# A change to a kernel

A Trainium2 kernel in raw Bass. Each change is traced through the code before it is run; then its result is given, and at the end why.

## The inputs

The reference program's inputs, by name, type and shape:

~~~text
x: float32 [32, 512, 512]
cond_1024: float32 [32, 512]
mask_BxS_bk0: bool [32, 512]
L0_cond_ada_w: float32 [512, 1536]
L0_cond_ada_b: float32 [1536]
L0_cond_ssm_w1: float32 [512, 512]
L0_cond_ssm_b1: float32 [512]
L0_cond_ssm_w2: float32 [512, 512]
L0_cond_ssm_b2: float32 [512]
L0_cond_bwd_w1: float32 [512, 512]
L0_cond_bwd_b1: float32 [512]
L0_cond_bwd_w2: float32 [512, 512]
L0_cond_bwd_b2: float32 [512]
L0_cond_ffada_w: float32 [512, 1536]
L0_cond_ffada_b: float32 [1536]
L0_cond_ff_w1: float32 [512, 1024]
L0_cond_ff_b1: float32 [1024]
L0_cond_ff_w2: float32 [1024, 512]
L0_cond_ff_b2: float32 [512]
~~~

## The kernel

This version passes the check below. Parts that the changes do not touch are left out, as marked.

~~~python
from contextlib import ExitStack
import concourse.bass as bass
from concourse import mybir
F32 = mybir.dt.float32
BF16 = mybir.dt.bfloat16
F32R = mybir.dt.float32r
U32 = mybir.dt.uint32
I32 = mybir.dt.int32
U8 = mybir.dt.uint8
ALU = mybir.AluOpType
ACT = mybir.ActivationFunctionType
AX = mybir.AxisListType
P = 128
EPS = 1e-6
DMA = 16
FREE = 1
def build(nc, x, cond, mask, ada_w, ada_b, ssm_w1, ssm_b1, ssm_w2, ssm_b2, bwd_w1, bwd_b1, bwd_w2, bwd_b2,
          ffada_w, ffada_b, ff_w1, ff_b1, ff_w2, ff_b2, out):
    B, S, D = x.shape
    T = B * S
    K = D // P
    J = S // P
    HID = ff_w1.shape[1]
    M = HID // P
    C = T // P
    HALF = M // 2
    FEW = 8
    assert HID == 2 * D and S == D and J == K and J * B == P == C and T < 1 << 23 and FEW < C // J
    NONE = float(8 * T)
    TURN_AFTER = [2, 3, 4, 5]
    ctx = ExitStack()
    with ctx:
        def sb(name, shape, dt=F32):
            return ctx.enter_context(nc.sbuf_tensor(name, shape, dt))
        def sem(name):
            return ctx.enter_context(nc.semaphore(name))
        w1_hi = sb("w1_hi", [P, K, HID], F32R)
        w1_lo = sb("w1_lo", [P, K, HID], F32R)
        w2_hi = sb("w2_hi", [P, M, D], F32R)
        w2_lo = sb("w2_lo", [P, M, D], F32R)
        h_hi = sb("h_hi", [P, M, S], F32R)
        h_lo = sb("h_lo", [P, M, S], F32R)
        y_hi = sb("y_hi", [P, K, S], F32R)
        y_lo = sb("y_lo", [P, K, S], F32R)
        full = sb("full", [P, 4, S])
        xhat = sb("xhat", [P, J, D])
        stage = sb("stage", [P, 3, K, D])
        raw_w2 = [stage[:, 0, :, :], stage[:, 1, :, :]]
        raw_ff_w2 = [stage[:, 2, :, :], stage[:, 0, :, :]]
        stage_raw = stage[:, 0:2, :, :].rearrange("p c k d -> p (c k d)")
        region = sb("region", [P, 24, 512])
        xg = region[:, 0:4, :]
        tab_ln = region[:, 4:12, :].rearrange("p (j t) d -> p j (t d)", j=J)
        tab_out = region[:, 12:20, :].rearrange("p (j t) d -> p j (t d)", j=J)
        xr = region[:, 20:24, :]
        x_sb = [region[:, 0:4, :], region[:, 4:8, :]]
        gate_sb = [region[:, 8:10, :], region[:, 10:12, :]]
        o_sb = [region[:, 12:16, :], region[:, 16:20, :]]
        cond_sb = region[0:B, 4, :]
        silu_sb = region[0:B, 5, :]
        b2_bwd = region[0:B, 6, :]
        rows_ln = region[0:B, 8:10, :]
        rows_out = full[0:B, 2:4, :]
        raw_w1 = region[:, 12:20, :]
        rows_b = region[0:B, 20:22, :]
        shift_scale_b = full[0:B, 0:2, :]
        siluT = region[:, 22, 0:K * B].rearrange("p (k b) -> p k b", k=K)
        diff = region[:, 23, 0:P]
        halves = region[:, 23, P:3 * P].bitcast(BF16)
        before = halves[:, 0:P]
        totals_before = halves[:, P:2 * P]
        ident = sb("ident", [P, P])[:, :]
        upto = sb("upto", [P, P], BF16)
        ones = sb("ones", [P, P], BF16)
        mask_bf = sb("mask_bf", [P, C], BF16)
        totals = sb("totals", [P, P], BF16)
        total = sb("total", [P, 1])
        finder = sb("finder", [P, P])
        col_no = sb("col_no", [P, 1])
        col_bits = sb("col_bits", [P, 3], U32)
        edges = sb("edges", [P, 2])
        slot_no = sb("slot_no", [P, S])
        slots = sb("slots", [P, J])
        place = sb("place", [P, J])
        mod_b = sb("mod_b", [P, B + 1, 2, K])
        mod_cur = sb("mod_cur", [P, 2, 2, K])
        b1_a = sb("b1_a", [P, M])
        b1_b = sb("b1_b", [P, M])
        mod_bias = sb("mod_bias", [P, 2, K])
        tok_no = sb("tok_no", [P, C + J], U32)
        row_no = sb("row_no", [P, C + J], U32)
        over_no = sb("over_no", [P, C + J], U32)
        idx_ln = sb("idx_ln", [P, 2, J], U32)
        idx_out = sb("idx_out", [P, 2, J], U32)
        idx_over = sb("idx_over", [P, J], U32)
        mask_u8 = sb("mask_u8", [P, C], U8)
        stats = sb("stats", [P, J, 6])
        mean_var = sb("mean_var", [P, J, 2])
        var_eps = sb("var_eps", [P, J])
# ... lines 100 to 102 left out
        runs = sb("runs", [1, 4], I32)
        is_none = full[:, 1, 0:C]
        ps_o = [ctx.enter_context(nc.psum_tensor(f"ps_o{j}", [P, 512], F32)) for j in range(J)]
        ps_h = [ctx.enter_context(nc.psum_tensor(f"ps_h{i}", [P, 512], F32)) for i in range(2)]
        ps_x = [ctx.enter_context(nc.psum_tensor(f"ps_x{i}", [P, 512], F32)) for i in range(2)]
        compact = nc.dram_tensor("compact_rows", [T + S, D], F32).ap()
        table_ln = nc.dram_tensor("table_ln", [B, 2 * D], F32).ap()
        table_out = nc.dram_tensor("table_out", [B, 2 * D], F32).ap()
        table_b = nc.dram_tensor("table_b", [B, 2 * D], F32).ap()
# ... lines 112 to 114 left out
        compact_blocks = compact.rearrange("(i j p) d -> i p j d", p=P, j=J)
        mask_in, cond_in, bias_in, b1_in = sem("mask_in"), sem("cond_in"), sem("bias_in"), sem("b1_in")
        ada_in = [sem(f"ada_in{i}") for i in range(6)]
        raw_w1_in, raw_w2_in = sem("raw_w1_in"), [sem("raw_w2_in0"), sem("raw_w2_in1")]
        ff_w1_in, ff_w2_in = sem("ff_w1_in"), [sem("ff_w2_in0"), sem("ff_w2_in1")]
        consts_set, zeros_set, ident_ready = sem("consts_set"), sem("zeros_set"), sem("ident_ready")
        silu_done, cond_turned, siluT_ready = sem("silu_done"), sem("cond_turned"), sem("siluT_ready")
        ada_done = sem("ada_done")
        dve_step = sem("dve_step")
        mask_ready, totals_ps, totals_ready, ranks_ps = (
            sem("mask_ready"), sem("totals_ps"), sem("totals_ready"), sem("ranks_ps"))
        slot_cols, places_ps, places_read = sem("slot_cols"), sem("places_ps"), sem("places_read")
        runs_ready, tab_asked = sem("runs_ready"), sem("tab_asked")
        rows_a_ready, rows_b_ready = sem("rows_a_ready"), sem("rows_b_ready")
        table_ln_out, table_out_out, table_b_out = sem("table_ln_out"), sem("table_out_out"), sem("table_b_out")
        mod_turned, mod_ready = sem("mod_turned"), sem("mod_ready")
        w1_hi_ready, w1_lo_ready = sem("w1_hi_ready"), sem("w1_lo_ready")
        w2_hi_ready, w2_lo_ready = sem("w2_hi_ready"), sem("w2_lo_ready")
        gated = sem("gated")
# ... lines 134 to 149 left out
        a_idx_ln, a_idx_out = sem("a_idx_ln"), sem("a_idx_out")
        a_x_in, a_tab_in = sem("a_x_in"), sem("a_tab_in")
        a_res_in = sem("a_res_in")
        a_scaled, a_biased = sem("a_scaled"), sem("a_biased")
# ... lines 154 to 156 left out
        b_idx_over, b_over_in = sem("b_idx_over"), sem("b_over_in")
        b_mod_cur, b_based = sem("b_mod_cur"), sem("b_based")
# ... lines 159 to 161 left out
        def thirds(w):
            return w.rearrange("(k p) (c n) -> c p k n", p=P, c=3)
        def wait_alone(eng, semaphore, value):
            eng.wait_ge(semaphore, value)
            eng.sem_inc(waited, 1)
        def flat(ap):
            return ap.rearrange("p k n -> p (k n)")
        def halves_of(w2):
            return [flat(w2[:, K * c:K * c + K, :]) for c in range(2)]
        def runs_of(eng):
            eng.wait_ge(runs_ready, 1)
            return eng.value_load(runs[0:1, 0:1], min_val=2, max_val=C // J - 1)
        @block.sync
        def _(sp):
# ... lines 176 to 184 left out
            def to_rows(vec):
                return vec.rearrange("(o w d) -> o w d", o=1, d=D).to_broadcast([B, vec.shape[0] // D, D])
            sp.dma_start(rows_ln[:, 0:1, :], to_rows(ada_b[D:2 * D])).then_inc(bias_in, DMA)
            sp.dma_start(rows_ln[:, 1:2, :], to_rows(ada_b[0:D])).then_inc(bias_in, DMA)
# ... lines 189 to 196 left out
            def load_ffada(c):
                sp.wait_ge(ada_done, c + 1)
                sp.dma_start(stage[:, c, :, :], thirds(ffada_w)[c]).then_inc(ada_in[3 + c], DMA)
            sp.wait_ge(rows_a_ready, 1)
# ... lines 201 to 204 left out
            with nc.allow_non_contiguous_dma(reason="single biases"):
                sp.dma_start(b1_a[:, 0:HALF], ssm_b1.rearrange("(m p) -> p m", p=P)).then_inc(b1_in, DMA)
                sp.dma_start(b1_a[:, HALF:M], bwd_b1.rearrange("(m p) -> p m", p=P)).then_inc(b1_in, DMA)
                sp.dma_start(b1_b[:, :], ff_b1.rearrange("(m p) -> p m", p=P)).then_inc(b1_in, DMA)
                sp.dma_start(mod_bias[:, :, :], ffada_b[0:2 * D].rearrange("(t k p) -> p t k", p=P, k=K)
                             ).then_inc(b1_in, DMA)
            sp.wait_ge(tab_asked, 1)
            load_ffada(1)
            for c, w2 in enumerate((ssm_w2, bwd_w2)):
                sp.wait_ge(ada_done, 4 + c)
                sp.dma_start(stage[:, c, :, :], w2.rearrange("(m p) n -> p m n", p=P)).then_inc(raw_w2_in[c], DMA)
            load_ffada(2)
            sp.wait_ge(rows_b_ready, 3)
            sp.dma_start(table_b.rearrange("b (t d) -> b t d", t=2), rows_b).then_inc(table_b_out, DMA)
            sp.wait_ge(w2_hi_ready, 2)
# ... lines 220 to 222 left out
            def load_ff_w2(c):
                sp.dma_start(raw_ff_w2[c], ff_w2.rearrange("(c m p) n -> c p m n", c=2, p=P)[c]
                             ).then_inc(ff_w2_in[c], DMA)
# ... lines 226 to 233 left out
            def load_row(s, u):
                sp.dma_start(x_sb[u], x_tiles[bass.ds(s, 1)].rearrange("o p j d -> (o p) j d")
                             ).then_inc(b_x_in[u], DMA)
                sp.dma_start(gate_sb[u], table_b[bass.ds(s, 1), :].rearrange("o (t d) -> o t d", t=2)
                             .to_broadcast([P, 2, D])).then_inc(b_gate_in[u], DMA)
            def store_new(i):
                sp.wait_ge(a.out_ready, J * i + J)
                sp.dma_start(compact_blocks[bass.ds(i, 1)].rearrange("o p j d -> (o p) j d"), xr
                             ).then_inc(a_stored, DMA)
            with sp.Fori(0, end - 1) as i:
                store_new(i)
            sp.wait_ge(table_b_out, DMA)
            sp.wait_ge(a.xhat_ready, J * end + J)
            load_row(0, 0)
            store_new(end - 1)
            load_row(1, 1)
            sp.wait_ge(w1_hi_ready, K + K // 2)
            sp.wait_ge(w1_lo_ready, K + K // 2)
            load_ff_w2(1)
            store_new(end)
            def store_row(s, u):
                sp.wait_ge(b.out_ready, J * s + J)
                sp.dma_start(out_tiles[bass.ds(s, 1)].rearrange("o p j d -> (o p) j d"), o_sb[u]
                             ).then_inc(b_stored[u], DMA)
# ... lines 258 to 268 left out
        def _(pool):
            def count_up(to, pattern, base, per_partition):
                nc.gpsimd.iota(to, pattern=pattern, base=base, channel_multiplier=per_partition,
                               allow_small_or_imprecise_dtypes=True).then_inc(consts_set, 1)
            count_up(diff, [[1, P]], 0, -1)
            nc.gpsimd.memset(ident, 0.0).then_inc(zeros_set, 1)
            count_up(col_no[:, :], [[0, 1]], 0, 1)
            count_up(slot_no[:, :], [[1, S]], 0, 0)
# ... lines 277 to 281 left out
            def power(pipe, t):
                pool.wait_ge(pipe.var_ready, t + 1)
                nc.gpsimd.tensor_tensor(out=rstd[:, :], in0=var_eps[:, :], in1=minus_half[:, :],
                                        op=ALU.pow).then_inc(pipe.rstd_ready, 1)
            def gather(to, table, index, done):
                nc.gpsimd.indirect_dma_start(out=to, out_offset=None, in_=table,
                                             in_offset=bass.IndirectOffsetOnAxis(ap=index, axis=0)).then_inc(done, DMA)
            def gather_x(t):
                wait_alone(pool, a_idx_ln, t + 1)
                for j in range(J):
                    gather(xg[:, j, :], x_rows, idx_ln[:, 0, j:j + 1], a_x_in)
            def gather_modulation():
                for j in range(J):
                    gather(tab_ln[:, j, :], table_ln, idx_ln[:, 1, j:j + 1], a_tab_in)
            def gather_residual(i):
                wait_alone(pool, a_idx_out, i + 1)
                for j in range(J):
                    gather(tab_out[:, j, :], table_out, idx_out[:, 1, j:j + 1], a_res_in)
                wait_alone(pool, a_stored, DMA * i + DMA)
                for j in range(J):
                    gather(xr[:, j, :], x_rows, idx_out[:, 0, j:j + 1], a_res_in)
# ... lines 303 to 309 left out
            def low_w2(raw, halves):
                for c in range(2):
                    pool.wait_ge(w2_hi_ready, halves + c + 1)
                    nc.gpsimd.tensor_tensor(halves_of(w2_lo)[c], flat(raw[c]), halves_of(w2_hi)[c].bitcast(F32),
                                            ALU.subtract).then_inc(w2_lo_ready, 1)
            low_w2(raw_w2, 0)
            pool.wait_ge(w1_hi_ready, K)
            pool.wait_ge(w1_lo_ready, K)
            pool.wait_ge(table_out_out, DMA)
            pool.wait_ge(table_b_out, DMA)
# ... lines 320 to 327 left out
            def overlay(u, loads, blocks):
                wait_alone(pool, b_x_in[u], DMA * loads)
                for j in range(J):
                    nc.gpsimd.indirect_dma_start(
                        out=x_sb[u][:, j, :], out_offset=None, in_=compact[0:blocks * S, :],
                        in_offset=bass.IndirectOffsetOnAxis(ap=idx_over[:, j:j + 1], axis=0),
                        bounds_check=blocks * S - 1, oob_is_err=False).then_inc(b_over_in, DMA)
# ... lines 335 to 339 left out
            low_w2(raw_ff_w2, 2)
            wait_alone(pool, a_stored, DMA * end + 2 * DMA)
            fills = pool.value_load(runs[0:1, 2:3], min_val=1, max_val=C // J)
            wait_alone(pool, a_filled, DMA * fills)
            def overlay_rest(blocks):
                def prepare_next(s, u, loads):
                    wait_alone(pool, b_idx_over, s + 2)
                    overlay(1 - u, loads, blocks)
                    power(b, s + 1)
                with pool.Fori(0, B // 2 - 1) as i:
                    for u in range(2):
                        prepare_next(2 * i + u, u, i + 1 + u)
                prepare_next(B - 2, 0, B // 2)
# ... lines 353 to 357 left out
        def _(act):
            act.wait_ge(cond_in, DMA)
            nc.scalar.activation(silu_sb, cond_sb, ACT.Silu).then_inc(silu_done, 1)
            def cut_w1(raw, k):
                nc.scalar.activation(w1_hi[:, k, :], raw[:, k * HID:(k + 1) * HID], ACT.Copy).then_inc(w1_hi_ready, 1)
            def cut_w2(raw, raw_in, c):
                act.wait_ge(raw_in[c], DMA)
                nc.scalar.activation(halves_of(w2_hi)[c], flat(raw[c]), ACT.Copy).then_inc(w2_hi_ready, 1)
# ... lines 366 to 368 left out
            def cut_hidden(pipe, s, b1, func):
                for m in range(M):
                    act.wait_ge(pipe.h_summed, M * s + m + 1)
                    if m >= 2:
                        act.wait_ge(pipe.h_lo_ready, M * s + m - 1)
                    nc.scalar.activation(full[:, m % 2, :], ps_h[m % 2][:, :], func, bias=b1[:, m:m + 1])
                    nc.scalar.activation(h_hi[:, m, :], ps_h[m % 2][:, :], func,
                                         bias=b1[:, m:m + 1]).then_inc(pipe.h_hi_ready, 1)
            def cut_input(pipe, t, u, first=lambda k: None):
                for k in range(K):
                    first(k)
# ... lines 380 to 382 left out
                    for to in (full[:, 2 + k % 2, :], y_hi[:, k, :]):
                        if u is None:
                            last = nc.scalar.activation(to, ps_x[k % 2][:, :], ACT.Copy)
                        else:
                            last = nc.scalar.activation(to, ps_x[k % 2][:, :], ACT.Identity,
                                                        scale=mod_cur[:, u, 0, k:k + 1], bias=mod_cur[:, u, 1, k:k + 1])
                    last.then_inc(pipe.y_hi_ready, 1)
            end = runs_of(act)
            act.wait_ge(b1_in, 4 * DMA)
            act.wait_ge(table_out_out, DMA)
            cut_input(a, 0, None)
# ... lines 394 to 401 left out
            cut_input(b, 0, 0, lambda k: cut_w1(stage_raw, k))
            act.wait_ge(a.o_summed, end + 1)
            for c in range(2):
                cut_w2(raw_ff_w2, ff_w2_in, c)
            def step_b(s, u):
                cut_hidden(b, s, b1_b, ACT.Gelu_apprx_tanh)
                act.wait_ge(b_mod_cur, s + 2)
                cut_input(b, s + 1, 1 - u)
# ... lines 410 to 415 left out
        def _(dve):
            steps = [0]
            def link(ins):
                steps[0] += 1
                ins.then_inc(dve_step, 1)
                dve.wait_ge(dve_step, steps[0])
# ... lines 422 to 425 left out
            dve.wait_ge(consts_set, 5)
            nc.vector.tensor_scalar(upto[:, :], diff, 0.0, None, ALU.is_ge).then_inc(mask_ready, 1)
            nc.vector.tensor_scalar(before, diff, 0.0, None, ALU.is_gt).then_inc(mask_ready, 1)
            dve.wait_ge(totals_ps, 1)
            link(nc.vector.tensor_copy(total[:, :], ps_x[1][:, 0:1]))
            nc.vector.tensor_scalar(totals[:, :], ones[:, :], total[:, 0:1], None, ALU.mult).then_inc(totals_ready, 1)
            nc.vector.tensor_scalar(totals_before, before, total[:, 0:1], None,
                                    ALU.mult).then_inc(totals_ready, 1)
            bits_j, bits_s = J.bit_length() - 1, S.bit_length() - 1
            link(nc.vector.tensor_copy(col_bits[:, 0:1], col_no[:, :]))
            nc.vector.tensor_scalar(col_bits[:, 1:2], col_bits[:, 0:1], bits_j, bits_s, ALU.logical_shift_right,
                                    ALU.logical_shift_left)
            link(nc.vector.tensor_scalar(col_bits[:, 2:3], col_bits[:, 0:1], J - 1, None, ALU.bitwise_and))
            link(nc.vector.tensor_tensor(col_bits[:, 0:1], col_bits[:, 1:2], col_bits[:, 2:3], ALU.bitwise_or))
            dve.wait_ge(cond_turned, 1)
            nc.vector.tensor_copy(siluT, ps_o[3][:, 0:K * B].rearrange("p (k b) -> p k b", k=K)).then_inc(siluT_ready, 1)
            dve.wait_ge(ranks_ps, 1)
            nc.vector.tensor_copy(finder[:, 0:P - 1], ps_h[0][:, 0:P - 1])
            link(nc.vector.tensor_copy(edges[:, 1:2], ps_h[0][:, P - 1:P]))
            link(nc.vector.tensor_tensor(edges[:, 0:1], edges[:, 1:2], total[:, :], ALU.subtract))
            link(nc.vector.tensor_copy(finder[:, P - 1:P], col_bits[:, 0:1]))
            def own(ins, steps, count):
                ins.then_inc(steps, 1)
                wait_alone(dve, steps, count)
            def choose_columns(t, column_of, scratch):
                own(nc.vector.tensor_scalar(scratch, slot_no[:, :], edges[:, 1:2], None, ALU.is_lt),
                    slot_cols, 3 * t + 1)
                own(nc.vector.scalar_tensor_tensor(out=column_of, in0=slot_no[:, :], scalar=edges[:, 0:1],
                                                   in1=scratch, op0=ALU.is_ge, op1=ALU.mult), slot_cols, 3 * t + 2)
                own(nc.vector.tensor_scalar(edges[:, :], edges[:, :], -float(S), None, ALU.add),
                    slot_cols, 3 * t + 3)
            def find_tokens(t, ps, scratch):
# ... lines 458 to 460 left out
                own(nc.vector.tensor_tensor(upto_slot, found[:, :, 0:P - 1],
                                               slots[:, :].rearrange("p (j o) -> p j o", o=1)
                                               .to_broadcast([P, J, P - 1]), ALU.is_le), places_read, 4 * t + 1)
                own(nc.vector.tensor_reduce(place[:, :], upto_slot, AX.X, ALU.add), places_read, 4 * t + 2)
                tok = tok_no[:, bass.ds(J * t, J)]
                own(nc.vector.scalar_tensor_tensor(out=tok, in0=place[:, :], scalar=float(J),
                                                      in1=found[:, :, P - 1], op0=ALU.mult, op1=ALU.add), places_read, 4 * t + 3)
                nc.vector.tensor_scalar(slots[:, :], slots[:, :], float(S), None, ALU.add)
                own(nc.vector.tensor_scalar(row_no[:, bass.ds(J * t, J)], tok, bits_s, None,
                                               ALU.logical_shift_right), places_read, 4 * t + 4)
            def copy_numbers(to, t):
                nc.vector.tensor_copy(to[:, 0, :], tok_no[:, bass.ds(J * t, J)])
                return nc.vector.tensor_copy(to[:, 1, :], row_no[:, bass.ds(J * t, J)])
            choose_columns(0, xhat[:, 0, :], xhat[:, 1, :])
            choose_columns(1, xhat[:, 2, :], xhat[:, 3, :])
            find_tokens(0, ps_x[0][:, :], xhat[:, 1, :])
            copy_numbers(idx_ln, 0).then_inc(a_idx_ln, 1)
            link(nc.vector.tensor_copy(runs_f[0:1, 0:1], ps_h[0][0:1, P:P + 1]))
            link(nc.vector.tensor_scalar(runs_f[0:1, 1:2], runs_f[0:1, 0:1], float(2 * S + 1), float(S - 1),
                                         ALU.max, ALU.add))
            link(nc.vector.tensor_scalar(runs_f[0:1, 2:3], runs_f[0:1, 1:2], 1.0 / S, -(S - 1) / (2.0 * S) - 1.0,
                                         ALU.mult, ALU.add))
            link(nc.vector.tensor_copy(runs[0:1, 0:1], runs_f[0:1, 2:3]))
            link(nc.vector.tensor_copy(runs_f[0:1, 3:4], runs[0:1, 0:1]))
            link(nc.vector.tensor_scalar(runs_f[0:1, 4:5], runs_f[0:1, 3:4], float(FEW - 1), float(C // J - FEW),
                                         ALU.is_gt, ALU.mult))
            link(nc.vector.tensor_scalar(runs[0:1, 1:2], runs_f[0:1, 4:5], float(FEW + 1), None, ALU.add))
            link(nc.vector.tensor_scalar(runs_f[0:1, 5:6], runs_f[0:1, 3:4], -float(S), None, ALU.mult))
            link(nc.vector.tensor_tensor(runs_f[0:1, 5:6], runs_f[0:1, 5:6], runs_f[0:1, 0:1], ALU.add))
            link(nc.vector.tensor_scalar(runs[0:1, 3:4], runs_f[0:1, 5:6], 1.0, None, ALU.max))
            link(nc.vector.tensor_scalar(runs_f[0:1, 3:4], runs_f[0:1, 3:4], 1.0, None, ALU.add))
            nc.vector.tensor_tensor(runs[0:1, 2:3], runs[0:1, 1:2], runs_f[0:1, 3:4],
                                    ALU.subtract).then_inc(runs_ready, 1)
            link(nc.vector.tensor_scalar(is_none, mask_bf[:, :], -(NONE + 1.0), NONE, ALU.mult, ALU.add))
            link(nc.vector.tensor_tensor(over_no[:, 0:C], ps_h[1][:, 0:C], is_none, ALU.add))
            link(nc.vector.memset(over_no[:, C:C + J], int(NONE)))
            def statistics(pipe, t, tokens):
                for j in range(J):
                    nc.vector.bn_stats(stats[:, j, :], tokens[:, j, :]).then_inc(pipe.stats_done, 1)
                wait_alone(dve, pipe.stats_done, J * t + J)
                for j in range(J):
                    nc.vector.bn_aggr(mean_var[:, j, :], stats[:, j, :]).then_inc(pipe.mean_done, 1)
                dve.wait_ge(pipe.mean_done, J * t + J)
                nc.vector.tensor_scalar(var_eps[:, :], mean_var[:, :, 1], EPS, None, ALU.add).then_inc(pipe.var_ready, 1)
            def normal(j, tokens):
                return nc.vector.tensor_scalar(xhat[:, j, :], tokens[:, j, :], mean_var[:, j, 0:1], rstd[:, j:j + 1],
                                               ALU.subtract, ALU.mult)
            def low_input(pipe, t, first=lambda k: None):
                for k in range(K):
                    first(k)
                    dve.wait_ge(pipe.y_hi_ready, K * t + k + 1)
                    nc.vector.tensor_tensor(y_lo[:, k, :], full[:, 2 + k % 2, :], y_hi[:, k, :].bitcast(F32),
                                            ALU.subtract).then_inc(pipe.y_lo_ready, 1)
            def low_hidden(pipe, s, between):
                for m in range(M):
                    dve.wait_ge(pipe.h_hi_ready, M * s + m + 1)
                    nc.vector.tensor_tensor(h_lo[:, m, :], full[:, m % 2, :], h_hi[:, m, :].bitcast(F32),
                                            ALU.subtract).then_inc(pipe.h_lo_ready, 1)
                    between(m)
            def low_w1(raw, chunks, k):
                dve.wait_ge(w1_hi_ready, chunks + k + 1)
                nc.vector.tensor_tensor(w1_lo[:, k, :], raw[:, k * HID:(k + 1) * HID],
                                        w1_hi[:, k, :].bitcast(F32), ALU.subtract).then_inc(w1_lo_ready, 1)
            def modulate_a(t):
                dve.wait_ge(a_tab_in, J * DMA * t + J * DMA)
                for j in range(J):
                    dve.wait_ge(a_scaled, 2 * J * t + j + 1)
                    nc.vector.tensor_tensor(xhat[:, j, :], xhat[:, j, :], tab_ln[:, j, 0:D],
                                            ALU.mult).then_inc(a_scaled, 1)
                for j in range(J):
                    dve.wait_ge(a_scaled, 2 * J * t + J + j + 1)
                    nc.vector.tensor_tensor(xhat[:, j, :], xhat[:, j, :], tab_ln[:, j, D:2 * D],
                                            ALU.add).then_inc(a.xhat_ready, 1)
            def statistics_a(t):
                dve.wait_ge(a_x_in, J * DMA * t + J * DMA)
                statistics(a, t, xg)
            def normal_a(t):
                dve.wait_ge(a.rstd_ready, t + 1)
                for j in range(J):
                    normal(j, xg).then_inc(a_scaled, 1)
            dve.wait_ge(bias_in, 7 * DMA)
            link(nc.vector.tensor_tensor(rows_out[:, 1, :], rows_out[:, 1, :], b2_bwd, ALU.add))
            dve.wait_ge(ada_done, 1)
            link(nc.vector.tensor_tensor(rows_ln[:, 1, :], ps_o[0][0:B, :], rows_ln[:, 1, :], ALU.add))
            link(nc.vector.tensor_scalar(rows_ln[:, 0, :], rows_ln[:, 0, :], 1.0, None, ALU.add))
            dve.wait_ge(ada_done, 2)
            nc.vector.tensor_tensor(rows_ln[:, 0, :], ps_o[1][0:B, :], rows_ln[:, 0, :], ALU.add
                                    ).then_inc(rows_a_ready, 1)
            find_tokens(1, ps_x[1][:, :], xhat[:, 3, :])
            dve.wait_ge(ada_done, 3)
            link(nc.vector.tensor_tensor(rows_out[:, 0, :], ps_o[2][0:B, :], rows_out[:, 0, :], ALU.add))
            nc.vector.tensor_tensor(rows_out[:, 1, :], rows_out[:, 0, :], rows_out[:, 1, :], ALU.mult
                                    ).then_inc(rows_a_ready, 1)
            for k in range(K):
                low_w1(raw_w1.rearrange("p t d -> p (t d)"), 0, k)
            statistics_a(0)
            normal_a(0)
            for c in range(2):
                dve.wait_ge(ada_done, 4 + c)
                nc.vector.tensor_copy(shift_scale_b[:, c, :], ps_o[c][0:B, :]).then_inc(rows_b_ready, 1)
            modulate_a(0)
            copy_numbers(idx_ln, 1).then_inc(a_idx_ln, 1)
            dve.wait_ge(b1_in, 4 * DMA)
            link(nc.vector.memset(mod_b[:, B, :, :], 0.0))
            link(nc.vector.tensor_scalar(mod_bias[:, 1, :], mod_bias[:, 1, :], 1.0, None, ALU.add))
            dve.wait_ge(mod_turned, 1)
            for c, to in enumerate((1, 0)):
                last = nc.vector.tensor_tensor(
                    mod_b[:, 0:B, to, :],
                    ps_o[3][:, c * K * B:(c + 1) * K * B].rearrange("p (k b) -> p b k", k=K),
                    mod_bias[:, c:c + 1, :].to_broadcast([P, B, K]), ALU.add)
            last.then_inc(mod_ready, 1)
            low_input(a, 0)
            wait_alone(dve, a.y_lo_ready, K)
            choose_columns(2, full[:, 2, :], full[:, 3, :])
            def new_rows(i):
                dve.wait_ge(a_res_in, 2 * J * DMA * i + 2 * J * DMA)
                for j in range(J):
                    nc.vector.tensor_tensor(xr[:, j, :], xr[:, j, :], tab_out[:, j, D:2 * D],
                                            ALU.add).then_inc(a_biased, 1)
                dve.wait_ge(a.o_summed, i + 1)
                for j in range(J):
                    nc.vector.tensor_tensor(tab_out[:, j, 0:D], ps_o[j][:, :], tab_out[:, j, 0:D],
                                            ALU.mult).then_inc(gated, 1)
                for j in range(J):
                    dve.wait_ge(gated, J * i + j + 1 + FREE)
                    dve.wait_ge(a_biased, J * i + j + 1)
                    nc.vector.tensor_tensor(xr[:, j, :], xr[:, j, :], tab_out[:, j, 0:D],
                                            ALU.add).then_inc(a.out_ready, 1)
            def copy_current(t, u):
                nc.vector.tensor_copy(idx_over[:, :], over_no[:, bass.ds(J * t, J)]).then_inc(b_idx_over, 1)
                nc.vector.tensor_copy(mod_cur[:, u, :, :], mod_b[:, bass.ds(t, 1), :, :].rearrange(
                    "p o t k -> p (o t) k")).then_inc(b_mod_cur, 1)
            copy_current(0, 0)
            end = runs_of(dve)
            dve.wait_ge(ada_done, 6)
            link(nc.vector.tensor_tensor(rows_b[:, 0, :], ps_o[2][0:B, :], rows_b[:, 0, :], ALU.add))
            nc.vector.tensor_tensor(rows_b[:, 1, :], rows_b[:, 0, :], rows_b[:, 1, :], ALU.mult
                                    ).then_inc(rows_b_ready, 1)
            with dve.Fori(0, end) as i:
                copy_numbers(idx_out, i).then_inc(a_idx_out, 1)
                def between(m):
                    if m == 1:
                        find_tokens(i + 2, ps_x[0][:, :], full[:, 3, :])
                    if m == 2:
                        statistics_a(i + 1)
                    if m == 4:
                        normal_a(i + 1)
                low_hidden(a, i, between)
                modulate_a(i + 1)
                copy_numbers(idx_ln, i + 2).then_inc(a_idx_ln, 1)
                low_input(a, i + 1)
                wait_alone(dve, a.y_lo_ready, K * i + 2 * K)
                choose_columns(i + 3, full[:, 2, :], full[:, 3, :])
                new_rows(i)
            def statistics_b(t, u, in_count):
                dve.wait_ge(b_over_in, J * DMA * t + J * DMA)
                dve.wait_ge(b_gate_in[u], in_count)
                statistics(b, t, x_sb[u])
            def normal_b(t, u):
                dve.wait_ge(b.rstd_ready, t + 1)
                for j in range(J):
                    normal(j, x_sb[u]).then_inc(b.xhat_ready, 1)
            def add_bias(u):
                for j in range(J):
                    nc.vector.tensor_tensor(x_sb[u][:, j, :], x_sb[u][:, j, :], gate_sb[u][:, 1, :],
                                            ALU.add).then_inc(b_based, 1)
            copy_numbers(idx_out, end).then_inc(a_idx_out, 1)
            def between(m):
                if m == 1:
                    statistics_b(0, 0, DMA)
                if m == 2:
                    normal_b(0, 0)
            low_hidden(a, end, between)
            low_input(b, 0, lambda k: low_w1(stage_raw, K, k))
            new_rows(end)
            add_bias(0)
            def gate_sub(u, j):
                nc.vector.tensor_tensor(o_sb[u][:, j, :], ps_o[j][:, :], gate_sb[u][:, 0, :], ALU.mult).then_inc(gated, 1)
            def add_sub(s, u, j):
                dve.wait_ge(gated, J * s + J * end + J + j + 1 + FREE)
                nc.vector.tensor_tensor(o_sb[u][:, j, :], o_sb[u][:, j, :], x_sb[u][:, j, :],
                                        ALU.add).then_inc(b.out_ready, 1)
            def step_b(s, u, pair):
                copy_current(s + 1, 1 - u)
                def between(m):
                    if m == 3:
                        statistics_b(s + 1, 1 - u, DMA * (pair + 1) + DMA * u)
                    if m == 5:
                        normal_b(s + 1, 1 - u)
# ... lines 651 to 662 left out
            step_b(B - 2, 0, B // 2 - 1)
            low_hidden(b, B - 1, lambda m: None)
            dve.wait_ge(b_stored[1], DMA * (B // 2 - 1) + FREE)
            for j in range(J):
                dve.wait_ge(b.o_summed, B + j)
                gate_sub(1, j)
                add_sub(B - 1, 1, j)
        @block.tensor
        def _(pe):
            def warm(count, to):
                for _ in range(count):
                    nc.tensor.matmul(to[:, :], slot_no[:, 0:P], slot_no[:, :], start=True, stop=True)
            pe.wait_ge(consts_set, 5)
            warm(1, ps_o[2])
            pe.wait_ge(mask_ready, 3)
            nc.tensor.matmul(ps_x[1][:, 0:1], mask_bf[:, :], ones[:, 0:1], start=True, stop=True).then_inc(totals_ps, 1)
            pe.wait_ge(ident_ready, 1)
            pe.wait_ge(silu_done, 1)
            for k in range(K):
                last = nc.tensor.transpose(ps_o[3][:, B * k:B * k + B], silu_sb[:, P * k:P * k + P], ident[0:B, 0:B])
            last.then_inc(cond_turned, 1)
            pe.wait_ge(totals_ready, 2)
            nc.tensor.matmul(ps_h[0][:, 0:P], mask_bf[:, :], upto[:, :], start=True, stop=False)
            nc.tensor.matmul(ps_h[0][:, 0:P], before, totals[:, :], start=False, stop=True)
            nc.tensor.matmul(ps_h[0][0:1, P:P + 1], totals[:, 0:1], ones[:, 0:1], start=True, stop=True)
            nc.tensor.matmul(ps_h[1][:, 0:C], upto[:, :], mask_bf[:, :], start=True, stop=False)
            nc.tensor.matmul(ps_h[1][:, 0:C], ones[:, :], totals_before, start=False, stop=True
                             ).then_inc(ranks_ps, 1)
            def look_up(t, ps, column_of):
                pe.wait_ge(slot_cols, 3 * t + 2)
                for j in range(J):
                    last = nc.tensor.matmul(ps[:, P * j:P * j + P], column_of[:, P * j:P * j + P], finder[:, :],
                                            start=True, stop=True)
                last.then_inc(places_ps, 1)
            warm(1, ps_o[2])
            look_up(0, ps_x[0], xhat[:, 0, :])
            def modulation(c, loaded):
                pe.wait_ge(ada_in[loaded], DMA)
                for k in range(K):
                    last = nc.tensor.matmul(ps_o[c][0:B, :], siluT[:, k, :], stage[:, c, k, :],
                                            start=(k == 0), stop=(k == K - 1))
                last.then_inc(ada_done, 1)
            pe.wait_ge(siluT_ready, 1)
            modulation(0, 0)
            look_up(1, ps_x[1], xhat[:, 2, :])
            modulation(1, 1)
            modulation(2, 2)
            end = runs_of(pe)
            last_tokens = pe.value_load(runs[0:1, 3:4], min_val=1, max_val=S)
            pe.wait_ge(rows_a_ready, 1)
            modulation(0, 3)
            modulation(1, 4)
            def turn_chunk(pipe, t, k):
                if k == 0:
                    pe.wait_ge(pipe.xhat_ready, J * t + J)
                if k >= 2:
                    pe.wait_ge(pipe.y_hi_ready, K * t + k - 1)
                for j in range(J):
                    last = nc.tensor.transpose(ps_x[k % 2][:, P * j:P * j + P], xhat[:, j, P * k:P * k + P], ident)
                last.then_inc(pipe.x_turned, 1)
            def layer1(pipe, s, chunks, width, between):
                for m in range(M):
                    if m >= 2:
                        pe.wait_ge(pipe.h_hi_ready, M * s + m - 1)
                    for k in range(K):
                        if m == 0:
                            pe.wait_ge(pipe.y_hi_ready, K * s + k + 1)
                            pe.wait_ge(pipe.y_lo_ready, K * s + k + 1)
                            pe.wait_ge(w1_hi_ready, chunks + k + 1)
                            pe.wait_ge(w1_lo_ready, chunks + k + 1)
                        w_hi, w_lo = w1_hi[:, k, P * m:P * m + P], w1_lo[:, k, P * m:P * m + P]
                        to, hi, lo = ps_h[m % 2][:, 0:width], y_hi[:, k, 0:width], y_lo[:, k, 0:width]
                        nc.tensor.matmul(to, w_hi, hi, start=(k == 0), stop=False)
                        nc.tensor.matmul(to, w_hi, lo, start=False, stop=False)
                        last = nc.tensor.matmul(to, w_lo, hi, start=False, stop=(k == K - 1))
                    last.then_inc(pipe.h_summed, 1)
                    between(m)
            def add_products(j, m):
                hi, lo = h_hi[:, m, P * j:P * j + P], h_lo[:, m, P * j:P * j + P]
                nc.tensor.matmul(ps_o[j][:, :], hi, w2_hi[:, m, :], start=(m == 0), stop=False)
                nc.tensor.matmul(ps_o[j][:, :], hi, w2_lo[:, m, :], start=False, stop=False)
                return nc.tensor.matmul(ps_o[j][:, :], lo, w2_hi[:, m, :], start=False, stop=(m == M - 1))
            def layer2(pipe, s, free, halves, subs, turn):
                pe.wait_ge(gated, free)
                for m in range(M):
                    if m % K == 0:
                        pe.wait_ge(w2_hi_ready, halves + m // K + 1)
                        pe.wait_ge(w2_lo_ready, halves + m // K + 1)
                    pe.wait_ge(pipe.h_hi_ready, M * s + m + 1)
                    pe.wait_ge(pipe.h_lo_ready, M * s + m + 1)
                    for j in range(subs):
                        last = add_products(j, m)
                    if m == M - 1:
                        last.then_inc(pipe.o_summed, 1)
                    if m in TURN_AFTER:
                        turn(TURN_AFTER.index(m))
            for c in range(2):
                pe.wait_ge(rows_b_ready, c + 1)
                for k in range(K):
                    last = nc.tensor.transpose(ps_o[3][:, (c * K + k) * B:(c * K + k + 1) * B],
                                               shift_scale_b[:, c, P * k:P * k + P], ident[0:B, 0:B])
            last.then_inc(mod_turned, 1)
            for k in range(K):
                turn_chunk(a, 0, k)
            def layer1_a(i, more=lambda m: None):
                def between(m):
                    if m == 0:
                        look_up(i + 2, ps_x[0], full[:, 2, :])
                    more(m)
                layer1(a, i, 0, S, between)
            def layer2_a(i):
                def turn(k):
                    if k == 0:
                        pe.wait_ge(places_read, 4 * i + 12)
                    turn_chunk(a, i + 1, k)
                layer2(a, i, J * i + FREE, 0, J, turn)
            def gate_b(m):
                if m == 2:
                    pe.wait_ge(rows_a_ready, 2)
                    modulation(2, 5)
            layer1_a(0, gate_b)
            pe.wait_ge(mod_ready, 1)
            pe.wait_ge(rows_b_ready, 3)
            layer2_a(0)
            with pe.Fori(1, end) as i:
                layer1_a(i)
                layer2_a(i)
            def last_supertile(width, subs):
                layer1(a, end, 0, width, lambda m: None)
                layer2(a, end, J * end + FREE, 0, subs, lambda k: turn_chunk(b, 0, k))
            with pe.If(last_tokens <= P):
                last_supertile(2 * P, 1)
            with pe.Else():
                last_supertile(S, J)
            def step_b(s):
                layer1(b, s, K, S, lambda m: None)
                layer2(b, s, J * s + J * end + J + FREE, 2, J, lambda k: turn_chunk(b, s + 1, k))
            with pe.Fori(0, B // 2 - 1) as i:
                for u in range(2):
                    step_b(2 * i + u)
            step_b(B - 2)
            layer1(b, B - 1, K, S, lambda m: None)
            wait_alone(pe, gated, J * (B - 1) + J * end + J + FREE)
            for j in range(J):
                for m in range(M):
                    if j == 0:
                        pe.wait_ge(b.h_hi_ready, M * (B - 1) + m + 1)
                        pe.wait_ge(b.h_lo_ready, M * (B - 1) + m + 1)
                    last = add_products(j, m)
                last.then_inc(b.o_summed, 1)
_INS = ['x', 'cond_1024', 'mask_BxS_bk0', 'L0_cond_ada_w', 'L0_cond_ada_b', 'L0_cond_ssm_w1', 'L0_cond_ssm_b1',
        'L0_cond_ssm_w2', 'L0_cond_ssm_b2', 'L0_cond_bwd_w1', 'L0_cond_bwd_b1', 'L0_cond_bwd_w2', 'L0_cond_bwd_b2',
        'L0_cond_ffada_w', 'L0_cond_ffada_b', 'L0_cond_ff_w1', 'L0_cond_ff_b1', 'L0_cond_ff_w2', 'L0_cond_ff_b2']
def kernel(**inputs):
# ... lines 817 to 822 left out
    for name in _INS:
        a = _np.ascontiguousarray(inputs[name])
        arrays[f"in_{name}"] = a
        args.append(nc.dram_tensor(f"in_{name}", a.shape, _mybir.dt.from_np(a.dtype), kind="ExternalInput").ap())
    shape = inputs['x'].shape
    args.append(nc.dram_tensor("out_0", shape, _mybir.dt.float32, kind="ExternalOutput").ap())
# ... lines 829 to 832 left out
~~~

## The check

Each version is built for the chip and then run in the instruction-level simulator with its race detector on. The run must end, and the outputs must be finite and agree with the reference within bounds. A version can fail by a data race, a semaphore race, a deadlock, NaN or inf, wrong values, a read of memory that it has not written, or a refusal by the build. The simulator fills memory that was never written with NaN and refuses most reads of bytes that still belong to an earlier tile.

## Change 1, to the kernel above

~~~diff
--- before.py
+++ after.py
@@ -63,7 +63,7 @@
         rows_out = full[0:B, 2:4, :]
         raw_w1 = region[:, 12:20, :]
         rows_b = region[0:B, 20:22, :]
-        shift_scale_b = full[0:B, 0:2, :]
+        shift_scale_b = region[0:B, 12:14, :]
         siluT = region[:, 22, 0:K * B].rearrange("p (k b) -> p k b", k=K)
         diff = region[:, 23, 0:P]
         halves = region[:, 23, P:3 * P].bitcast(BF16)
@@ -555,11 +555,33 @@
                 low_w1(raw_w1.rearrange("p t d -> p (t d)"), 0, k)
             statistics_a(0)
             normal_a(0)
+            modulate_a(0)
+            copy_numbers(idx_ln, 1).then_inc(a_idx_ln, 1)
+            low_input(a, 0)
+            wait_alone(dve, a.y_lo_ready, K)
+            choose_columns(2, full[:, 2, :], full[:, 3, :])
+            def new_rows(i):
+                dve.wait_ge(a_res_in, 2 * J * DMA * i + 2 * J * DMA)
+                for j in range(J):
+                    nc.vector.tensor_tensor(xr[:, j, :], xr[:, j, :], tab_out[:, j, D:2 * D],
+                                            ALU.add).then_inc(a_biased, 1)
+                dve.wait_ge(a.o_summed, i + 1)
+                for j in range(J):
+                    nc.vector.tensor_tensor(tab_out[:, j, 0:D], ps_o[j][:, :], tab_out[:, j, 0:D],
+                                            ALU.mult).then_inc(gated, 1)
+                for j in range(J):
+                    dve.wait_ge(gated, J * i + j + 1 + FREE)
+                    dve.wait_ge(a_biased, J * i + j + 1)
+                    nc.vector.tensor_tensor(xr[:, j, :], xr[:, j, :], tab_out[:, j, 0:D],
+                                            ALU.add).then_inc(a.out_ready, 1)
+            def copy_current(t, u):
+                nc.vector.tensor_copy(idx_over[:, :], over_no[:, bass.ds(J * t, J)]).then_inc(b_idx_over, 1)
+                nc.vector.tensor_copy(mod_cur[:, u, :, :], mod_b[:, bass.ds(t, 1), :, :].rearrange(
+                    "p o t k -> p (o t) k")).then_inc(b_mod_cur, 1)
+            dve.wait_ge(w1_lo_ready, K)
             for c in range(2):
                 dve.wait_ge(ada_done, 4 + c)
                 nc.vector.tensor_copy(shift_scale_b[:, c, :], ps_o[c][0:B, :]).then_inc(rows_b_ready, 1)
-            modulate_a(0)
-            copy_numbers(idx_ln, 1).then_inc(a_idx_ln, 1)
             dve.wait_ge(b1_in, 4 * DMA)
             link(nc.vector.memset(mod_b[:, B, :, :], 0.0))
             link(nc.vector.tensor_scalar(mod_bias[:, 1, :], mod_bias[:, 1, :], 1.0, None, ALU.add))
@@ -570,33 +592,12 @@
                     ps_o[3][:, c * K * B:(c + 1) * K * B].rearrange("p (k b) -> p b k", k=K),
                     mod_bias[:, c:c + 1, :].to_broadcast([P, B, K]), ALU.add)
             last.then_inc(mod_ready, 1)
-            low_input(a, 0)
-            wait_alone(dve, a.y_lo_ready, K)
-            choose_columns(2, full[:, 2, :], full[:, 3, :])
-            def new_rows(i):
-                dve.wait_ge(a_res_in, 2 * J * DMA * i + 2 * J * DMA)
-                for j in range(J):
-                    nc.vector.tensor_tensor(xr[:, j, :], xr[:, j, :], tab_out[:, j, D:2 * D],
-                                            ALU.add).then_inc(a_biased, 1)
-                dve.wait_ge(a.o_summed, i + 1)
-                for j in range(J):
-                    nc.vector.tensor_tensor(tab_out[:, j, 0:D], ps_o[j][:, :], tab_out[:, j, 0:D],
-                                            ALU.mult).then_inc(gated, 1)
-                for j in range(J):
-                    dve.wait_ge(gated, J * i + j + 1 + FREE)
-                    dve.wait_ge(a_biased, J * i + j + 1)
-                    nc.vector.tensor_tensor(xr[:, j, :], xr[:, j, :], tab_out[:, j, 0:D],
-                                            ALU.add).then_inc(a.out_ready, 1)
-            def copy_current(t, u):
-                nc.vector.tensor_copy(idx_over[:, :], over_no[:, bass.ds(J * t, J)]).then_inc(b_idx_over, 1)
-                nc.vector.tensor_copy(mod_cur[:, u, :, :], mod_b[:, bass.ds(t, 1), :, :].rearrange(
-                    "p o t k -> p (o t) k")).then_inc(b_mod_cur, 1)
             copy_current(0, 0)
-            end = runs_of(dve)
             dve.wait_ge(ada_done, 6)
             link(nc.vector.tensor_tensor(rows_b[:, 0, :], ps_o[2][0:B, :], rows_b[:, 0, :], ALU.add))
             nc.vector.tensor_tensor(rows_b[:, 1, :], rows_b[:, 0, :], rows_b[:, 1, :], ALU.mult
                                     ).then_inc(rows_b_ready, 1)
+            end = runs_of(dve)
             with dve.Fori(0, end) as i:
                 copy_numbers(idx_out, i).then_inc(a_idx_out, 1)
                 def between(m):
@@ -711,7 +712,6 @@
             last_tokens = pe.value_load(runs[0:1, 3:4], min_val=1, max_val=S)
             pe.wait_ge(rows_a_ready, 1)
             modulation(0, 3)
-            modulation(1, 4)
             def turn_chunk(pipe, t, k):
                 if k == 0:
                     pe.wait_ge(pipe.xhat_ready, J * t + J)
@@ -756,12 +756,6 @@
                         last.then_inc(pipe.o_summed, 1)
                     if m in TURN_AFTER:
                         turn(TURN_AFTER.index(m))
-            for c in range(2):
-                pe.wait_ge(rows_b_ready, c + 1)
-                for k in range(K):
-                    last = nc.tensor.transpose(ps_o[3][:, (c * K + k) * B:(c * K + k + 1) * B],
-                                               shift_scale_b[:, c, P * k:P * k + P], ident[0:B, 0:B])
-            last.then_inc(mod_turned, 1)
             for k in range(K):
                 turn_chunk(a, 0, k)
             def layer1_a(i, more=lambda m: None):
@@ -776,11 +770,20 @@
                         pe.wait_ge(places_read, 4 * i + 12)
                     turn_chunk(a, i + 1, k)
                 layer2(a, i, J * i + FREE, 0, J, turn)
-            def gate_b(m):
+            def modulation_b(m):
+                if m == 0:
+                    modulation(1, 4)
+                if m == 1:
+                    for c in range(2):
+                        pe.wait_ge(rows_b_ready, c + 1)
+                        for k in range(K):
+                            last = nc.tensor.transpose(ps_o[3][:, (c * K + k) * B:(c * K + k + 1) * B],
+                                                       shift_scale_b[:, c, P * k:P * k + P], ident[0:B, 0:B])
+                    last.then_inc(mod_turned, 1)
                 if m == 2:
                     pe.wait_ge(rows_a_ready, 2)
                     modulation(2, 5)
-            layer1_a(0, gate_b)
+            layer1_a(0, modulation_b)
             pe.wait_ge(mod_ready, 1)
             pe.wait_ge(rows_b_ready, 3)
             layer2_a(0)
~~~

### Trace

1. The diff in order.
 - `shift_scale_b` moves from `full[0:B, 0:2, :]` to `region[0:B, 12:14, :]`. Those bytes also belong to `raw_w1`, `tab_out` and later `o_sb[0]`.
 - DVE: `modulate_a(0)`, `copy_numbers(idx_ln, 1)`, `low_input(a, 0)`, the wait on `a.y_lo_ready`, `choose_columns(2, ...)` and the two helper definitions move ahead of the `shift_scale_b` copies. `dve.wait_ge(w1_lo_ready, K)` is new.
 - DVE: the moved block leaves the place between `last.then_inc(mod_ready, 1)` and `copy_current(0, 0)`. `end = runs_of(dve)` moves after the `rows_b` work.
 - PE: `modulation(1, 4)` (bank `ps_o[1]`, `ada_done`) leaves the prologue, as do the `shift_scale_b` transposes into `ps_o[3]` (`mod_turned`).
 - PE: `modulation_b` runs these in `layer1_a(0)` at m = 0 and m = 1. At m = 2 it keeps `modulation(2, 5)`.

2. Does the new home of `shift_scale_b` collide with reads of `raw_w1`? For k = 0..K-1, `low_w1` waits for `w1_hi_ready` k+1, so the ACT reads of chunk k are finished. The DVE reads increment `w1_lo_ready`. The added `dve.wait_ge(w1_lo_ready, K)` stands before the copies and covers both readers. The second wave of increments comes much later from `low_input(b, ...)`, so it cannot meet this wait.

3. Does the first `tab_out` gather overwrite the shift rows before PE has read them? `gather_residual(0)` begins with `wait_alone(pool, a_idx_out, i + 1)`. That increment is issued by DVE inside the Fori, after `dve.wait_ge(mod_turned, 1)`. PE raises `mod_turned` on the last transpose, and its matmuls complete in program order. The chain is transpose, `mod_turned`, `a_idx_out`, gather. It holds.

4. Is there a cycle among PE, DVE, ACT and SP?
 - DVE in `low_input(a, 0)` needs `y_hi_ready`. This comes from ACT after `turn_chunk(a, 0, k)`, which PE now reaches after `modulation(0, 3)` (`ada_done` = 4).
 - PE at m = 0 needs y and w1, then `look_up(2, ...)` with `slot_cols` >= 8. `choose_columns(2, ...)` supplies that before any wait for `ada_done` 5.
 - `modulation(1, 4)` needs `ada_in[4]`, which SP issues after `tab_asked` and `ada_done` >= 2. It gives `ada_done` = 5.
 - DVE then copies both halves, so `rows_b_ready` = 2. PE at m = 1 transposes and raises `mod_turned`.
 - SP loads `bwd_w2` at `ada_done` 5 and then issues `load_ffada(2)`. PE at m = 2 needs `h_hi_ready` >= 1. ACT gives that for m = 0 without any `h_lo_ready` wait, so `modulation(2, 5)` gives `ada_done` = 6 before DVE enters `low_hidden`.

 The printed lines close without a cycle. The order of `power(a, 0)` against `low_w2(raw_w2, 0)` on Pool lies in the omitted lines 303 to 309, and the ACT lines 394 to 401 are also unseen. No guess is made there.

5. PSUM. `modulation(1, 4)` writes `ps_o[1]`, whose old DVE reader ended before `rows_a_ready` 1, which PE has waited for. The transposes write `ps_o[3]`, last read for `siluT`, and PE passed `siluT_ready`. `layer2_a(0)` waits for `mod_ready` and `rows_b_ready` 3 before it overwrites banks `ps_o[0]` to `ps_o[3]`. The DVE copy of `ps_o[0]` and the PE write of `ps_o[1]` are in different banks. Transposes take fp32 SBUF rows starting at partition 0 with `ident[0:B, 0:B]`, as before, so the operands stay legal.

6. `full[:, 0:2, :]` has lost its shift rows. ACT writes `full[:, 0]` and `full[:, 1]` after `h_summed` 1 and 2, and no shift reader remains there. `is_none` was read under a `link` long before. The scratch `full[:, 2:4]` is chosen only after `wait_alone(dve, a.y_lo_ready, K)`, so `low_input` has finished with it.

7. `copy_numbers(idx_ln, 1)` still follows `modulate_a(0)`, which waited for `a_tab_in`, and `statistics_a(0)` waited for `a_x_in`. Both index readers are therefore done.

8. Neighbours on DVE where the block was removed. The sequence now reads:
 - `dve.wait_ge(mod_turned, 1)`
 - `tensor_tensor(mod_b[:, 0:B, 1, :], ...)`
 - `tensor_tensor(mod_b[:, 0:B, 0, :], ...)` with `last.then_inc(mod_ready, 1)`
 - `copy_current(0, 0)`: `tensor_copy(idx_over[:, :], over_no[:, 0:J])`, then `tensor_copy(mod_cur[:, 0, :, :], mod_b[:, 0:1, :, :] ...)`

 The last instruction reads row 0 of `mod_b`, both planes, which the two `tensor_tensor` instructions have just written. Is there a DVE wait between them? `mod_ready` is waited for only by PE (`pe.wait_ge(mod_ready, 1)`). The `idx_over` copy increments `b_idx_over`, which DVE does not wait for. The next DVE wait, `dve.wait_ge(ada_done, 6)`, comes after the read.

9. What ordered this pair in the earlier version? `low_input(a, 0)` stood between them, followed by `wait_alone(dve, a.y_lo_ready, K)`, whose increments come from DVE instructions later than the `mod_b` writes. The three `own` waits in `choose_columns(2, ...)` followed. Any of these puts the writes before the read, and all of them now precede the writes.

10. Could being on one engine be enough? The Trainium skill's VectorE page says the pipeline drain is not a data-visibility fence and that a same-engine read after write needs a semaphore. It also reports that one intervening DVE op removed the stale read on silicon. The `idx_over` copy is such an op, so the numbers may come out right on a chip. The check, however, runs a race detector, and an intervening copy supplies no semaphore relation. The printed code treats such pairs strictly: `link` after `mod_bias`, `own` after each `edges` step, `a_scaled` and `gated` waits before re-reading. The `mod_b` to `mod_cur` pair is the one with nothing.

11. Do the other moved neighbours have the same gap? `rows_b[:, 0, :]` keeps its `link`. `over_no` was written under `link`. `shift_scale_b` is read only by PE, after `rows_b_ready`. The `mod_bias` read follows its own `link`. `runs_of(dve)` only moves later, and its `end` is first used in `dve.Fori(0, end)`.

12. Weighing. The aliasing in `region` and the PE move close on the printed waits, and a deadlock would need an unseen Pool or ACT order. The unordered DVE write of `mod_b` and read in `copy_current(0, 0)` occurs on every schedule, before the first supertile loop. The forecast is that the race detector reports a data race on `mod_b`.

Verdict before the run: it fails with a data race (chance of passing: 7 in 100).

### Result

The version failed with a data race.

~~~text
RaceCondition: Single-core race (core 0)
READ(mod_b) without proper synchronization with prior op WRITE(mod_b) which is DVE instruction #94, but this READ is only synchronized with DVE instructions through #93.
Prior Instruction I-1312 : DVE TensorTensor wait:S[mod_turned]>=1 out=[dt.float32@mod_b_set+4:[[264, 128], [8, 32], [1, 4]]] in=[dt.float32@ps_o3_set:[[512, 128], [1, 32], [32, 4]], dt.float32@mod_bias_set:[[8, 128], [0, 32], [1, 4]]] op=AluOpType.add 
Current Instruction I-1315 : DVE TensorCopy out=[dt.float32@mod_cur_set:[[16, 128], [1, 8]]] in=[dt.float32@mod_b_set:[[264, 128], [1, 8]]]  update:S[b_mod_cur]++1
~~~

## Trying a fix

Step 8 found this fault. DVE #94, I-1312, writes `mod_b` plane 1, offset 4; the `mod_cur` copy I-1315 reads all 8 elements of row 0, synchronized only through #93. A DVE wait on `mod_ready`, raised by the later plane write, covers both writes.

~~~diff
--- before.py
+++ after.py
@@ -593,4 +593,5 @@
                     mod_bias[:, c:c + 1, :].to_broadcast([P, B, K]), ALU.add)
             last.then_inc(mod_ready, 1)
+            dve.wait_ge(mod_ready, 1)
             copy_current(0, 0)
             dve.wait_ge(ada_done, 6)
~~~

`mod_ready` rises once, on the second plane write, so the wait puts both DVE writes before `copy_current(0, 0)`. It needs nothing from another engine and adds no increment, so it should add neither a deadlock nor a wrong count. The run already got past `mod_turned`, which supports the moved order so far. The remaining risk is a fault hidden behind this race, in the first supertile or in an omitted line; a pass is much likelier. Chance of passing: 88 in 100.

The patched version passed the check.

The pass confirms that the one wait removes the reported race and that no second fault was hidden behind it in the simulator; the patched version was not run on a chip. The patch cures the fault with a real ordering. All of the change is kept. The wait also puts the `idx_over` copy after the second `mod_b` write, which the race did not require. The printed lines show no other place to mend.

## Why change 1 failed

The deciding rule: by the Trainium skill's VectorE page the pipeline drain does not make a same-engine read-after-write safe, and the race detector wants a wait or an explicit drain between the two, which an intervening copy does not supply. Before the change, waits on increments from DVE instructions issued after the `mod_b` writes, in `low_input(a, 0)` and `choose_columns(2, ...)`, protected the read. The page also measured that one intervening DVE op removes the stale read, so harm on a chip is unclear.

The trace in hindsight. The forecast was right. Step 8 decided it, by listing the DVE neighbours left adjacent and finding that only PE waited for `mod_ready`. Step 9 named what had protected the pair, and step 10 gave the rule along with the chip caveat. These three steps hold.

Step 4 rested partly on left-out Pool and ACT lines, and said so. The patched version differs from the failing one by one wait, so its pass settles, for the simulator only, the doubts about deadlock, about `region[0:B, 12:14, :]`, and about the moved PE work in `ps_o[1]` and `ps_o[3]`.

To carry over. When a block is moved away from between a DVE write and a DVE read of the same bytes, list the waits that leave with it. Then check that DVE still has an explicit drain between them, or still waits, before the read, for an increment carried by the write or by a later DVE compute instruction, or for one of another engine that is ordered after such an increment. An increment that only PE waits for does not order DVE with itself unless DVE then waits for something that PE raises after its wait, or for an increment of another engine that is ordered after that.
